# A change to a kernel

A Trainium2 kernel in Tile. Each change is traced through the code before it is run; then its result is given, and at the end why.

## The inputs

The reference program's inputs, by name, type and shape:

~~~text
x: float32 [1, 128, 256]
ctx_768: float32 [1, 12544, 192]
L0_xattn_Wq: float32 [256, 256]
L0_xattn_bq: float32 [256]
L0_xattn_Wk: float32 [192, 256]
L0_xattn_bk: float32 [256]
L0_xattn_Wv: float32 [192, 256]
L0_xattn_bv: float32 [256]
L0_xattn_W1: float32 [256, 512]
L0_xattn_b1: float32 [512]
L0_xattn_W2: float32 [512, 256]
L0_xattn_b2: float32 [256]
L0_attn_c_attn_w: float32 [256, 768]
L0_attn_c_attn_b: float32 [768]
L0_attn_c_proj_w: float32 [256, 256]
L0_attn_c_proj_b: float32 [256]
L0_ffn_Wg: float32 [256, 8]
L0_ffn_bg: float32 [8]
L0_ffn_W1: float32 [8, 256, 1024]
L0_ffn_b1: float32 [8, 1024]
L0_ffn_W2: float32 [8, 1024, 256]
L0_ffn_b2: float32 [8, 256]
L1_xattn_Wq: float32 [256, 1024]
L1_xattn_Wk: float32 [192, 1024]
L1_xattn_Wv: float32 [192, 1024]
L1_xattn_Wo: float32 [1024, 256]
L1_xattn_bo: float32 [256]
L1_attn_W: float32 [256, 256]
L1_ffn_router_kernel_DE: float32 [256, 8]
L1_ffn_kernel_gating_EDF: float32 [8, 256, 512]
L1_ffn_kernel_up_EDF: float32 [8, 256, 512]
L1_ffn_kernel_down_EFD: float32 [8, 512, 256]
~~~

## The kernel

This version passes the check below. Parts that the changes do not touch are left out, as marked.

~~~python
from contextlib import ExitStack
import concourse.bass as bass
import concourse.tile as tile
from concourse import mybir
from concourse.masks import make_identity
from concourse._compat import with_exitstack
F32 = mybir.dt.float32
AF = mybir.ActivationFunctionType
ALU = mybir.AluOpType
AX = mybir.AxisListType
P = 128
D = 256
C = 192
SK = 12544
NH = 16
NE = 8
KB = 512
EPS = 1e-5
ROW_BV, ROW_XB2, ROW_AV, ROW_PROJ, ROW_BO, ROW_BG = 0, 256, 512, 768, 1024, 1280
ROWS = 1288
COL_BQ, COL_BK, COL_XB1, COL_AQK, COL_B1 = 0, 2, 4, 8, 12
COLS = 76
@with_exitstack
def perceiver(ctx: ExitStack, tc: tile.TileContext, a: dict, out: bass.AP):
# ... lines 25 to 40 stand in the diff
        k, n = ap.shape
        t = pool.tile([P, k // P, n], F32, tag=tag or name, name=name)
        nc.sync.dma_start(t, ap.rearrange("(c p) n -> p c n", p=P))
        return t
    def context_weight(pool, name, ap):
        n = ap.shape[1]
        lo = pool.tile([P, n], F32, tag=name + "_lo", name=name + "_lo")
        hi = pool.tile([P, n], F32, tag=name + "_hi", name=name + "_hi")
        nc.sync.dma_start(lo, ap[0:P, :])
        nc.sync.dma_start(hi[0:64, :], ap[P:C, :])
        nc.sync.dma_start(hi[64:P, :], ap[P:C, :])
        return lo, hi
    ident = const.tile([P, P], F32, name="ident")
    make_identity(nc, ident)
    ones = const.tile([P, P], F32, name="ones")
    nc.gpsimd.memset(ones, 1.0)
    headmask = const.tile([P, 8], F32, name="headmask")
    nc.gpsimd.memset(headmask, 1.0)
    nc.gpsimd.affine_select(
        out=headmask, in_=headmask, compare_op=ALU.is_ge, fill=0.0, base=0,
        pattern=[[-16, 8]], channel_multiplier=1,
    )
    nc.gpsimd.affine_select(
# ... lines 64 to 69 stand in the diff
        out=causal, in_=causal, compare_op=ALU.is_ge, fill=-1e10, base=0,
        pattern=[[-1, P]], channel_multiplier=1,
    )
    rank = const.tile([P, NE], F32, name="rank")
    for e in range(NE):
        nc.gpsimd.memset(rank[:, e : e + 1], float(NE - e))
    eps = const.tile([P, 1], F32, name="eps")
    nc.gpsimd.memset(eps, EPS)
    rows = const.tile([1, ROWS], F32, name="rows")
    cols = const.tile([P, COLS], F32, name="cols")
    nc.sync.dma_start(cols, a["cols"])
    nc.sync.dma_start(rows, a["rows"])
    def add_row(ps, off, n, start=False, rows=rows):
        nc.tensor.matmul(ps, ones[0:1, :], rows[0:1, off : off + n], start=start, stop=True)
    def layernorm(x, name):
        stats = small.tile([P, nc.vector.BN_STATS_DIM], F32, tag="bnst", name=name + "_st")
        nc.vector.bn_stats(stats, x)
        mv = small.tile([P, nc.vector.BN_AGGR_DIM], F32, tag="bnmv", name=name + "_mv")
        nc.vector.bn_aggr(mv, stats)
        std = small.tile([P, 1], F32, tag="std", name=name + "_std")
        nc.scalar.activation(std, mv[:, 1:2], AF.Sqrt, bias=eps)
        rstd = small.tile([P, 1], F32, tag="rstd", name=name + "_rstd")
        nc.vector.reciprocal(rstd, std)
        xn = xp.tile([P, D], F32, tag="xn", name=name)
        nc.vector.tensor_scalar(xn, x, mv[:, 0:1], rstd, ALU.subtract, ALU.mult)
        return xn, transposed(xp, xn, 2, name + "T", tag="xnT")
    def transposed(pool, t, n, name, tag):
        tT = pool.tile([P, n, P], F32, tag=tag, name=name)
        for g in range(0, n, 4):
            m = min(4, n - g)
            pt = ps_t(f"{name}_ps{g}")
            for i in range(m):
                nc.tensor.transpose(pt[:, i * P : (i + 1) * P], t[:, (g + i) * P : (g + i + 1) * P], ident)
            nc.vector.tensor_copy(tT[:, g : g + m, :].rearrange("p c n -> p (c n)"), pt[:, : m * P])
        return tT
    def residual(x, ps, name):
        y = xp.tile([P, D], F32, tag="x", name=name)
        nc.vector.tensor_tensor(y, ps, x, ALU.add)
        return y
    def block_diagonal(pool, qT, chunk, qbd):
        nc.vector.tensor_tensor(
            qbd[:, 8 * chunk : 8 * chunk + 8, :],
            qT.unsqueeze(1).to_broadcast([P, 8, P]),
            headmask.unsqueeze(2).to_broadcast([P, 8, P]),
            ALU.mult,
        )
    def normalised(pool, acc, hd, name):
        rden = small.tile([P, NH], F32, tag="rden", name=name + "_rden")
        nc.vector.reciprocal(rden, acc[:, :, hd])
        o = pool.tile([P, NH, hd], F32, tag="o", name=name)
        nc.vector.tensor_tensor(
            o, acc[:, :, 0:hd], rden.unsqueeze(2).to_broadcast([P, NH, hd]), ALU.mult
        )
# ... lines 123 to 257 stand in the diff
        pr = small.tile([P, NE], F32, tag="r_e", name=name + "_e")
        nc.scalar.activation(pr, logits, AF.Exp, bias=nmax)
        tot = small.tile([P, 1], F32, tag="r_tot", name=name + "_tot")
        nc.vector.tensor_reduce(tot, pr, AX.X, ALU.add)
        rtot = small.tile([P, 1], F32, tag="r_rtot", name=name + "_rtot")
        nc.vector.reciprocal(rtot, tot)
        prob = small.tile([P, NE], F32, tag="r_p", name=name + "_p")
        nc.vector.tensor_scalar(prob, pr, rtot, None, ALU.mult)
        best = []
        for i in range(2):
            m = small.tile([P, 1], F32, tag=f"r_m{i}", name=f"{name}_m{i}")
            nc.vector.tensor_reduce(m, prob, AX.X, ALU.max)
            at = small.tile([P, NE], F32, tag=f"r_at{i}", name=f"{name}_at{i}")
            nc.vector.scalar_tensor_tensor(at, prob, m, rank, ALU.is_equal, ALU.mult)
            first = small.tile([P, 1], F32, tag=f"r_first{i}", name=f"{name}_first{i}")
            nc.vector.tensor_reduce(first, at, AX.X, ALU.max)
            oh = small.tile([P, NE], F32, tag=f"r_oh{i}", name=f"{name}_oh{i}")
            nc.vector.tensor_scalar(oh, at, first, None, ALU.is_equal)
            best.append((m, oh))
            if i == 0:
                rest = small.tile([P, NE], F32, tag="r_rest", name=name + "_rest")
                nc.vector.scalar_tensor_tensor(rest, oh, -2.0, prob, ALU.mult, ALU.add)
                prob = rest
        return best
    def combined(best, ws, scale, name):
        w = small.tile([P, NE], F32, tag="r_w", name=name + "_w")
        nc.vector.tensor_scalar(w, best[0][1], ws[0], None, ALU.mult)
        w2 = small.tile([P, NE], F32, tag="r_w2", name=name + "_w2")
        nc.vector.scalar_tensor_tensor(w2, best[1][1], ws[1], w, ALU.mult, ALU.add)
        w3 = small.tile([P, NE], F32, tag="r_w3", name=name + "_w3")
        nc.vector.tensor_scalar(w3, w2, scale, None, ALU.mult)
        return w3
    with tc.tile_pool(name="l0w", bufs=1) as lw:
        xwq = weight(lw, "xwq", a["L0_xattn_Wq"])
        xwk = context_weight(lw, "xwk", a["L0_xattn_Wk"])
        xwv = context_weight(lw, "xwv", a["L0_xattn_Wv"])
        load_context()
        xw1 = weight(lw, "xw1", a["L0_xattn_W1"])
        xw2 = weight(lw, "xw2", a["L0_xattn_W2"])
        caw = weight(lw, "caw", a["L0_attn_c_attn_w"])
        cpw = weight(lw, "cpw", a["L0_attn_c_proj_w"])
        with tc.tile_pool(name="l0x", bufs=1) as work:
            _, xnT = layernorm(x, "ln0")
            pb = ps_mm("bvb_ps")
# ... lines 302 to 308 stand in the diff
                    nc.tensor.matmul(
                        pq[:, :P], xwq[:, c, j * P : (j + 1) * P], xnT[:, c, :], start=(c == 0), stop=(c == 1)
                    )
                qT = work.tile([P, P], F32, tag="qT", name=f"x0_qT{j}", bufs=2)
# ... lines 313 to 323 stand in the diff
                for c in range(2):
                    nc.tensor.matmul(
                        ph[:, f * P : (f + 1) * P], xw1[:, c, f * P : (f + 1) * P], oT[:, c, :],
                        start=(c == 0), stop=(c == 1),
                    )
            hT = work.tile([P, 4, P], F32, name="x0_hT")
            for f in range(4):
                nc.vector.tensor_scalar(
                    hT[:, f, :], ph[:, f * P : (f + 1) * P], cols[:, COL_XB1 + f : COL_XB1 + f + 1], 0.0,
                    ALU.add, ALU.max,
                )
            py = ps_mm("x0_py")
            for f in range(4):
                nc.tensor.matmul(py[:, :D], hT[:, f, :], xw2[:, f, :], start=(f == 0), stop=False)
            add_row(py[:, :D], ROW_XB2, D)
            x = residual(x, py[:, :D], "x1")
        with tc.tile_pool(name="l0a", bufs=1) as work:
            _, xnT = layernorm(x, "ln1")
            qbd = work.tile([P, NH, P], F32, tag="qbd", name="a0_qbd")
            kT = work.tile([P, 2, P], F32, name="a0_kT")
            for j in range(4):
                pq = ps_mm(f"a0_pq{j}")
                for c in range(2):
                    nc.tensor.matmul(
                        pq[:, :P], caw[:, c, j * P : (j + 1) * P], xnT[:, c, :], start=(c == 0), stop=(c == 1)
                    )
                b = cols[:, COL_AQK + j : COL_AQK + j + 1]
                if j < 2:
                    qT = work.tile([P, P], F32, tag="qT", name=f"a0_qT{j}", bufs=2)
                    nc.vector.tensor_scalar(qT, pq[:, :P], b, 0.25, ALU.add, ALU.mult)
                    block_diagonal(work, qT, j, qbd)
                else:
                    nc.scalar.activation(kT[:, j - 2, :], pq[:, :P], AF.Identity, bias=b)
            pv = ps_mm("a0_pv")
            for c in range(2):
                nc.tensor.matmul(pv[:, :D], xnT[:, c, :], caw[:, c, 2 * D : 3 * D], start=(c == 0), stop=False)
            add_row(pv[:, :D], ROW_AV, D)
            v = work.tile([P, NH, 17], F32, name="a0_v")
            nc.gpsimd.memset(v[:, :, 16:17], 1.0)
            nc.vector.tensor_copy(v[:, :, 0:16], pv[:, :D].rearrange("p (h d) -> p h d", d=16))
            acc = work.tile([P, NH, 17], F32, name="a0_acc")
            for g in range(2):
                st = ps_wide(f"a0_s{g}").rearrange("p a (b n) -> p (a b) n", n=P)
                for e in range(8):
                    nc.tensor.matmul(st[:, e, :], qbd[:, 8 * g + e, :], kT[:, g, :], start=True, stop=True)
                sm = work.tile([P, 8, P], F32, tag="sm", name=f"a0_sm{g}", bufs=2)
                nc.vector.tensor_tensor(sm, st, causal.unsqueeze(1).to_broadcast([P, 8, P]), ALU.add)
                nmax = small.tile([P, 8], F32, tag="a_nmax", name=f"a0_nmax{g}")
                nc.vector.tensor_reduce(nmax, sm, AX.X, ALU.max, negate=True)
                sh = work.tile([P, 8, P], F32, tag="sh", name=f"a0_sh{g}", bufs=2)
                nc.vector.tensor_tensor(sh, sm, nmax.unsqueeze(2).to_broadcast([P, 8, P]), ALU.add)
                p = work.tile([P, 8, P], F32, tag="ap", name=f"a0_p{g}", bufs=2)
                nc.scalar.activation(p, sh, AF.Exp)
                pT = transposed(work, p.rearrange("p e n -> p (e n)"), 8, f"a0_pT{g}", tag="apT")
                av = ps_mm(f"a0_av{g}")
                for e in range(8):
                    nc.tensor.matmul(
                        av[:, e * 17 : (e + 1) * 17], pT[:, e, :], v[:, 8 * g + e, :], start=True, stop=True
                    )
                nc.vector.tensor_copy(
                    acc[:, 8 * g : 8 * g + 8, :].rearrange("p h d -> p (h d)"), av[:, : 8 * 17]
                )
            o = normalised(work, acc, 16, "a0_o")
            oT = transposed(work, o, 2, "a0_oT", tag="oT")
            py = ps_mm("a0_py")
            for c in range(2):
                nc.tensor.matmul(py[:, :D], oT[:, c, :], cpw[:, c, :], start=(c == 0), stop=False)
            add_row(py[:, :D], ROW_PROJ, D)
            x = residual(x, py[:, :D], "x2")
    lw = ctx.enter_context(tc.tile_pool(name="l1w", bufs=1))
    wg = weight(lw, "wg", a["L0_ffn_Wg"])
    with tc.tile_pool(name="l0f", bufs=2) as work:
        b2 = work.tile([1, NE * D], F32, name="f0_b2", bufs=1)
        nc.sync.dma_start(b2, a["L0_ffn_b2"].rearrange("(o e) d -> o (e d)", o=1))
        _, xnT = layernorm(x, "ln2")
        pl = ps_mm("f0_pl")
        for c in range(2):
            nc.tensor.matmul(pl[:, :NE], xnT[:, c, :], wg[:, c, :], start=(c == 0), stop=False)
        add_row(pl[:, :NE], ROW_BG, NE)
        best = router(pl[:, :NE], "f0")
        den = small.tile([P, 1], F32, tag="den", name="f0_den")
        nc.vector.tensor_scalar(den, best[0][0], best[1][0], 1e-6, ALU.add, ALU.add)
        rden = small.tile([P, 1], F32, tag="rden1", name="f0_rden")
# ... lines 407 to 414 stand in the diff
                    nc.tensor.matmul(
                        st[:, f, :], w1[:, c, f * P : (f + 1) * P], xnT[:, c, :], start=(c == 0), stop=(c == 1)
                    )
            hb = work.tile([P, 8, P], F32, tag="hb", name=f"f0_hb{e}")
            b1 = cols[:, COL_B1 + 8 * e : COL_B1 + 8 * e + 8]
            nc.vector.tensor_tensor(hb, st, b1.unsqueeze(2).to_broadcast([P, 8, P]), ALU.add)
            hT = work.tile([P, 8, P], F32, tag="hT", name=f"f0_hT{e}")
            nc.scalar.activation(hT, hb, AF.Gelu_apprx_tanh)
            py = ps_mm(f"f0_py{e}")
            for f in range(8):
                nc.tensor.matmul(py[:, :D], hT[:, f, :], w2[:, f, :], start=(f == 0), stop=False)
            add_row(py[:, :D], e * D, D, rows=b2)
            y = xp.tile([P, D], F32, tag="x", name=f"x3_{e}")
            nc.vector.scalar_tensor_tensor(y, py[:, :D], we[:, e : e + 1], x, ALU.mult, ALU.add)
            x = y
    ywq = weight(lw, "ywq", a["L1_xattn_Wq"])
    ywk = context_weight(lw, "ywk", a["L1_xattn_Wk"])
    ywv = context_weight(lw, "ywv", a["L1_xattn_Wv"])
    ywo = weight(lw, "ywo", a["L1_xattn_Wo"])
    awT = weight(lw, "awT", a["L1_attn_WT"])
    wr = weight(lw, "wr", a["L1_ffn_router_kernel_DE"])
    with tc.tile_pool(name="l1x", bufs=1) as work:
        _, xnT = layernorm(x, "ln3")
        qT = work.tile([P, 8, P], F32, name="x1_qT")
        for g in range(2):
            pq = ps_mm(f"x1_pq{g}")
            for i in range(4):
                j = 4 * g + i
                for c in range(2):
                    nc.tensor.matmul(
                        pq[:, i * P : (i + 1) * P], ywq[:, c, j * P : (j + 1) * P], xnT[:, c, :],
                        start=(c == 0), stop=(c == 1),
                    )
# ... lines 448 to 458 stand in the diff
            nc.tensor.matmul(py[:, :D], oT[:, j, :], ywo[:, j, :], start=(j == 0), stop=False)
        add_row(py[:, :D], ROW_BO, D)
        x = residual(x, py[:, :D], "x4")
    with tc.tile_pool(name="l1a", bufs=1) as work:
        xn, xnT = layernorm(x, "ln4")
        pc = ps_mm("a1_pc")
        for c in range(2):
            nc.tensor.matmul(pc[:, :D], ones, awT[:, c, :], start=(c == 0), stop=(c == 1))
        wsum = work.tile([P, D], F32, name="a1_wsum")
        nc.scalar.copy(wsum, pc[:, :D])
        ps = ps_mm("a1_ps")
        for c in range(2):
            nc.tensor.matmul(ps[:, :P], xnT[:, c, :], xnT[:, c, :], start=(c == 0), stop=(c == 1))
        nmax = small.tile([P, 1], F32, tag="s_nmax", name="a1_nmax")
        nc.vector.tensor_reduce(nmax, ps[:, :P], AX.X, ALU.max, negate=True)
        nb = small.tile([P, 1], F32, tag="s_nb", name="a1_nb")
        nc.vector.tensor_scalar(nb, nmax, 1.0 / 16.0, None, ALU.mult)
        ex = work.tile([P, P], F32, name="a1_e")
        nc.scalar.activation(ex, ps[:, :P], AF.Exp, bias=nb, scale=1.0 / 16.0)
        tot = small.tile([P, 1], F32, tag="s_tot", name="a1_tot")
        nc.vector.tensor_reduce(tot, ex, AX.X, ALU.add)
        rtot = small.tile([P, 1], F32, tag="s_rtot", name="a1_rtot")
        nc.vector.reciprocal(rtot, tot)
        pr = work.tile([P, P], F32, name="a1_p")
        nc.vector.tensor_scalar(pr, ex, rtot, None, ALU.mult)
        vac = work.tile([P, P], F32, name="a1_vac")
        nc.vector.scalar_tensor_tensor(vac, pr, 0.01, pr, ALU.is_lt, ALU.mult)
        vs = small.tile([P, 1], F32, tag="s_vs", name="a1_vs")
        nc.vector.tensor_reduce(vs, vac, AX.X, ALU.add)
        sp = work.tile([P, P], F32, name="a1_sp")
        nc.vector.tensor_tensor(sp, pr, vac, ALU.subtract)
        ss = small.tile([P, 1], F32, tag="s_ss", name="a1_ss")
        nc.vector.tensor_reduce(ss, sp, AX.X, ALU.add)
        ss1 = small.tile([P, 1], F32, tag="s_ss1", name="a1_ss1")
        nc.vector.tensor_scalar(ss1, ss, 1e-9, None, ALU.add)
        rs = small.tile([P, 1], F32, tag="s_rs", name="a1_rs")
        nc.vector.reciprocal(rs, ss1)
        spn = work.tile([P, P], F32, name="a1_spn")
        nc.vector.tensor_scalar(spn, sp, rs, None, ALU.mult)
        spT = transposed(work, spn, 1, "a1_spT", tag="spT")
        pa = ps_mm("a1_pa")
        nc.tensor.matmul(pa[:, :D], spT[:, 0, :], xn, start=True, stop=True)
        x = residual(x, pa[:, :D], "x5a")
        vs1 = small.tile([P, 1], F32, tag="s_vs1", name="a1_vs1")
        nc.vector.tensor_scalar(vs1, vs, 0.01, None, ALU.mult)
        y = xp.tile([P, D], F32, tag="x", name="x5")
        nc.vector.scalar_tensor_tensor(y, wsum, vs1, x, ALU.mult, ALU.add)
        x = y
    with tc.tile_pool(name="l1f", bufs=2) as work:
        _, xnT = layernorm(x, "ln5")
        pl = ps_mm("f1_pl")
        for c in range(2):
            nc.tensor.matmul(pl[:, :NE], xnT[:, c, :], wr[:, c, :], start=(c == 0), stop=(c == 1))
        best = router(pl[:, :NE], "f1")
        dif = small.tile([P, 1], F32, tag="dif", name="f1_dif")
        nc.vector.tensor_tensor(dif, best[1][0], best[0][0], ALU.subtract)
        e2 = small.tile([P, 1], F32, tag="e2", name="f1_e2")
        nc.scalar.activation(e2, dif, AF.Exp)
        den = small.tile([P, 1], F32, tag="den", name="f1_den")
        nc.vector.tensor_scalar(den, e2, 1.0, None, ALU.add)
        rden = small.tile([P, 1], F32, tag="rden1", name="f1_rden")
# ... lines 520 to 536 stand in the diff
            fuse = work.tile([P, 4, P], F32, tag="fuse", name=f"f1_fuse{e}")
            nc.vector.tensor_tensor(fuse.rearrange("p f n -> p (f n)"), st[:, 1, :], act, ALU.mult)
            py = ps_mm(f"f1_py{e}")
            for f in range(4):
                nc.tensor.matmul(py[:, :D], fuse[:, f, :], wd[:, f, :], start=(f == 0), stop=(f == 3))
            y = xp.tile([P, D], F32, tag="x", name=f"x6_{e}")
            nc.vector.scalar_tensor_tensor(y, py[:, :D], we[:, e : e + 1], x, ALU.mult, ALU.add)
            x = y
    nc.sync.dma_start(out[0], x)
_AS_GIVEN = [
    "x", "L0_xattn_Wq", "L0_xattn_Wk", "L0_xattn_Wv", "L0_xattn_W1", "L0_xattn_W2",
    "L0_attn_c_attn_w", "L0_attn_c_proj_w", "L0_ffn_Wg", "L0_ffn_W1", "L0_ffn_W2", "L0_ffn_b2",
    "L1_xattn_Wq", "L1_xattn_Wk", "L1_xattn_Wv", "L1_xattn_Wo", "L1_ffn_router_kernel_DE",
    "L1_ffn_kernel_gating_EDF", "L1_ffn_kernel_up_EDF", "L1_ffn_kernel_down_EFD",
]
def kernel(**inputs):
    import numpy as np
    import concourse.bacc as bacc
    from concourse.bass_utils import run_bass_kernel_spmd as run
    i = {k: np.asarray(v) for k, v in inputs.items()}
    lay = {k: i[k] for k in _AS_GIVEN}
    lay["ctxT"] = i["ctx_768"][0].T
    lay["L1_attn_WT"] = i["L1_attn_W"].T
    lay["rows"] = np.concatenate(
        [
            i["L0_xattn_bv"], i["L0_xattn_b2"], i["L0_attn_c_attn_b"][2 * D :], i["L0_attn_c_proj_b"],
            i["L1_xattn_bo"], i["L0_ffn_bg"],
        ]
    ).reshape(1, ROWS)
    lay["cols"] = np.concatenate(
        [
            v.reshape(-1, P)
            for v in (
                i["L0_xattn_bq"], i["L0_xattn_bk"], i["L0_xattn_b1"], i["L0_attn_c_attn_b"][: 2 * D],
                i["L0_ffn_b1"],
# ... lines 572 to 582 left out
    out = nc.dram_tensor("out_0_dram", (1, P, D), F32, kind="ExternalOutput").ap()
# ... lines 584 to 587 left out
~~~

## The check

Each version is built for the chip and then run in the instruction-level simulator with its race detector on. The run must end, and the outputs must be finite and agree with the reference within bounds. A version can fail by a data race, a semaphore race, a deadlock, NaN or inf, wrong values, a read of memory that it has not written, or a refusal by the build. The simulator fills memory that was never written with NaN and refuses most reads of bytes that still belong to an earlier tile. Tile gives a tile its slot at its first write; tiles of one tag take their slots in the order in which the code first writes them, while other ready work may be reordered; a deadlock over slots is found when the kernel is built.

## Change 1, to the kernel above

~~~diff
--- before.py
+++ after.py
@@ -25,16 +25,14 @@
     nc = tc.nc
     const = ctx.enter_context(tc.tile_pool(name="const", bufs=1))
     ctxp = ctx.enter_context(tc.tile_pool(name="ctxp", bufs=1))
-    ffnw = ctx.enter_context(tc.tile_pool(name="ffnw", bufs=2))
     xp = ctx.enter_context(tc.tile_pool(name="xp", bufs=2))
     small = ctx.enter_context(tc.tile_pool(name="small", bufs=4))
     psum = ctx.enter_context(tc.tile_pool(name="psum", bufs=2, space=bass.MemoryType.PSUM))
-    def ps_wide(name):
-        return psum.tile([P, 2, KB], F32, tag="wide", name=name)
-    def ps_t(name):
-        return psum.tile([P, KB], F32, tag="t", name=name)
-    def ps_mm(name):
-        return psum.tile([P, KB], F32, tag="mm", name=name)
+    def ps_s(name):
+        return psum.tile([P, 2, KB], F32, tag="s", name=name)
+    def ps_w(name):
+        return psum.tile([P, KB], F32, tag="w", name=name, bufs=4)
+    ps_wide, ps_t, ps_mm = ps_s, ps_w, ps_w
     x = xp.tile([P, D], F32, tag="x", name="x0")
     nc.sync.dma_start(x, a["x"][0])
     def weight(pool, name, ap, tag=None):
@@ -64,6 +62,11 @@
         out=headmask, in_=headmask, compare_op=ALU.is_ge, fill=0.0, base=15,
         pattern=[[16, 8]], channel_multiplier=-1,
     )
+    parity = const.tile([P, 2], F32, name="parity")
+    for u in range(2):
+        nc.vector.tensor_reduce(
+            parity[:, u : u + 1], headmask.rearrange("p (i u) -> p u i", u=2)[:, u, :], AX.X, ALU.add
+        )
     causal = const.tile([P, P], F32, name="causal")
     nc.gpsimd.memset(causal, 0.0)
     nc.gpsimd.affine_select(
@@ -123,135 +126,204 @@
         return o.rearrange("p h d -> p (h d)")
     NB = (SK + KB - 1) // KB
     ctx_lo, ctx_hi = [], []
+    def width(b):
+        return min(KB, SK - b * KB)
     def load_context():
         for i in range((NB + 1) // 2):
             k0 = i * 2 * KB
             w = min(2 * KB, SK - k0)
             lo = ctxp.tile([P, w], F32, tag=f"ctx_lo{i}", name=f"ctx_lo{i}")
-            hi = ctxp.tile([P, min(KB, w)], F32, tag=f"ctx_hi{i}", name=f"ctx_hi{i}")
+            hi = ctxp.tile([P, w // 2], F32, tag=f"ctx_hi{i}", name=f"ctx_hi{i}")
             nc.sync.dma_start(lo, a["ctxT"][0:P, k0 : k0 + w])
-            for s in range(0, w, KB):
-                n = min(KB, w - s)
-                r = 64 * (s // KB)
-                nc.sync.dma_start(hi[r : r + 64, :n], a["ctxT"][P:C, k0 + s : k0 + s + n])
+            n = min(KB, w)
+            src = a["ctxT"][P:C, k0 : k0 + w].rearrange("c (b r n) -> c b r n", r=2, n=n // 2)
+            for r in range(2):
+                nc.sync.dma_start(
+                    hi[64 * r : 64 * r + 64, :].rearrange("c (b n) -> c b n", n=n // 2), src[:, :, r, :]
+                )
             ctx_lo.append(lo)
             ctx_hi.append(hi)
-    def cross_attention(work, name, hd, head_q, wk, wv, bk=None, bv=None):
-        hpc = P // hd
-        ppc = hpc // 2
-        npair = NH // 2
-        acc = work.tile([P, NH, hd + 1], F32, tag="acc", name=name + "_acc", bufs=1)
-        negmax = [
-            work.tile([P, NH], F32, tag=f"negmax{i}", name=f"{name}_negmax{i}", bufs=1) for i in range(2)
-        ]
-        steps = [(b, p) for b in range(NB) for p in range(npair)]
-        kvs, scores = {}, {}
-        def project(t):
-            b, pair = steps[t]
-            if pair % ppc:
+    def context(b):
+        n = width(b)
+        lo = ctx_lo[b // 2][:, (b % 2) * KB : (b % 2) * KB + n]
+        hi = ctx_hi[b // 2][:, (b % 2) * (KB // 2) : (b % 2) * (KB // 2) + n // 2]
+        return lo, hi, n
+    def project_keys(name, wk, b, j0, evacuate):
+        lo, hi, n = context(b)
+        h = n // 2
+        ps = [ps_w(f"{name}_pk{b}_{j0 + i}") for i in range(2)]
+        def tiled():
+            for i, r in ((0, 0), (1, 1), (0, 1), (1, 0)):
+                js = slice((j0 + i) * P, (j0 + i + 1) * P)
+                nc.tensor.matmul(
+                    ps[i][:, r * h : (r + 1) * h], wk[1][64 * r : 64 * r + 64, js],
+                    hi[64 * r : 64 * r + 64, :], start=(i == r), stop=False, skip_group_check=True,
+                )
+        def whole():
+            for i in range(2):
+                js = slice((j0 + i) * P, (j0 + i + 1) * P)
+                nc.tensor.matmul(
+                    ps[i][:, :n], wk[0][:, js], lo, start=False, stop=True, skip_group_check=True
+                )
+        return tiled, whole, [lambda i=i: evacuate(i, ps[i][:, :n]) for i in range(2)]
+    def project_values(name, wv, b, i0, cs, evacuate):
+        lo, hi, n = context(b)
+        nk = n // P
+        m = cs.stop - cs.start
+        ps = [ps_w(f"{name}_pv{b}_{cs.start}_{i0}_{r}") for r in range(2)]
+        def tiled():
+            for r in range(2):
+                nc.tensor.matmul(
+                    ps[r][:, :m], hi[64 * r : 64 * r + 64, i0 * P : (i0 + 1) * P],
+                    wv[1][64 * r : 64 * r + 64, cs], start=True, stop=False, skip_group_check=True,
+                )
+        def whole():
+            for r in range(2):
+                kc = i0 + r * (nk // 2)
+                nc.tensor.matmul(
+                    ps[r][:, :m], lo[:, kc * P : (kc + 1) * P], wv[0][:, cs],
+                    start=False, stop=True, skip_group_check=True,
+                )
+        return tiled, whole, [lambda r=r: evacuate(i0 + r * (nk // 2), ps[r][:, :m]) for r in range(2)]
+    def cross_attention(work, name, hd, score, units, values):
+        mt = 32 if hd == 16 else 64
+        npt = P // mt
+        no = 4 // npt
+        acc = work.tile([P, NH, hd], F32, tag="acc", name=name + "_acc")
+        den = work.tile([P, NH], F32, tag="den", name=name + "_den")
+        negmax = [work.tile([P, NH], F32, tag=f"negmax{i}", name=f"{name}_negmax{i}") for i in range(2)]
+        steps = [(b, g) for b in range(NB) for g in range(4)]
+        ps, sums, keeps, oTs = {}, {}, {}, {}
+        def scores(t):
+            b, g = steps[t]
+            st = [ps_s(f"{name}_s{t}_{i}") for i in range(2)]
+            score(b, g, st)
+            if g == 0:
+                sums[b] = small.tile([P, NH], F32, tag="sum", name=f"{name}_sum{b}", bufs=3)
+                if b:
+                    keeps[b] = small.tile([P, NH], F32, tag="keep", name=f"{name}_keep{b}", bufs=3)
+            ps[t] = work.tile([P, 4, KB], F32, tag="p", name=f"{name}_p{t}", bufs=2)
+            return st
+        def maxima(t, st, i):
+            b, g = steps[t]
+            n = width(b)
+            now, old = negmax[b % 2], negmax[1 - b % 2]
+            hs = slice(4 * g + 2 * i, 4 * g + 2 * i + 2)
+            if b == 0:
+                nc.vector.tensor_reduce(now[:, hs], st[i][:, :, :n], AX.X, ALU.max, negate=True)
                 return
-            j = pair // ppc
-            n = min(KB, SK - b * KB)
-            nk = n // P
-            lo = ctx_lo[b // 2][:, (b % 2) * KB : (b % 2) * KB + n]
-            r = 64 * (b % 2)
-            hi = ctx_hi[b // 2][r : r + 64, :n]
-            js = slice(j * P, (j + 1) * P)
-            pk = ps_mm(f"{name}_pk{b}_{j}")
-            nc.tensor.matmul(pk[:, :n], wk[0][:, js], lo, start=True, stop=False)
-            nc.tensor.matmul(pk[:, :n], wk[1][r : r + 64, js], hi, start=False, stop=True)
-            kT = work.tile([P, KB], F32, tag="kT", name=f"{name}_kT{b}_{j}", bufs=3)
-            if bk is None:
-                nc.scalar.copy(kT[:, :n], pk[:, :n])
+            mine = small.tile([P, 2], F32, tag="mine", name=f"{name}_mine{t}_{i}")
+            nc.vector.tensor_reduce(mine, st[i][:, :, :n], AX.X, ALU.max, negate=True)
+            nc.vector.tensor_tensor(now[:, hs], mine, old[:, hs], ALU.min)
+        def exponents(t, st, i):
+            b, g = steps[t]
+            n = width(b)
+            for u in range(2):
+                h = 4 * g + 2 * i + u
+                nc.scalar.activation(
+                    ps[t][:, 2 * i + u, :n], st[i][:, u, :n], AF.Exp, bias=negmax[b % 2][:, h : h + 1],
+                    accum_out=sums[b][:, h : h + 1],
+                )
+        def keep(t):
+            b, g = steps[t]
+            if b == 0:
+                return
+            hs = slice(4 * g, 4 * g + 4)
+            fall = small.tile([P, 4], F32, tag="fall", name=f"{name}_fall{t}")
+            nc.vector.tensor_tensor(fall, negmax[b % 2][:, hs], negmax[1 - b % 2][:, hs], ALU.subtract)
+            nc.scalar.activation(keeps[b][:, hs], fall, AF.Exp)
+        def transposes(t):
+            b, g = steps[t]
+            p = ps.pop(t)
+            out = []
+            for kc in range(width(b) // P):
+                pt = ps_w(f"{name}_pt{t}_{kc}")
+                for i in range(4):
+                    nc.tensor.transpose(pt[:, i * P : (i + 1) * P], p[:, i, kc * P : (kc + 1) * P], ident)
+                pT = work.tile([P, KB], F32, tag="pT", name=f"{name}_pT{t}_{kc}", bufs=5)
+                if kc % 2:
+                    nc.scalar.copy(pT, pt)
+                else:
+                    nc.vector.tensor_copy(pT, pt)
+                out.append(pT)
+            return out
+        def attend(t, pTs):
+            b, g = steps[t]
+            o = ps_w(f"{name}_o{t}")
+            for kc, pT in enumerate(pTs):
+                for i in range(4):
+                    r, c = mt * (i % npt), P * (i // npt)
+                    nc.tensor.matmul(
+                        o[r : r + mt, c : c + P], values(b, kc, g, i), pT[:, i * P : (i + 1) * P],
+                        start=(kc == 0 and i < npt), stop=(kc == len(pTs) - 1), skip_group_check=True,
+                    )
+            if g == 0:
+                oTs[b] = work.tile([P, 4 * no, P], F32, tag="oTs", name=f"{name}_oTs{b}", bufs=2)
+            nc.vector.tensor_copy(
+                oTs[b][:, g * no : (g + 1) * no, :].rearrange("p c n -> p (c n)"), o[:, : no * P]
+            )
+        def gather(b):
+            oT = oTs.pop(b)
+            if b:
+                kb = keeps.pop(b)
+                nc.gpsimd.tensor_tensor(acc, acc, kb.unsqueeze(2).to_broadcast([P, NH, hd]), ALU.mult)
+                nc.gpsimd.tensor_tensor(den, den, kb, ALU.mult)
+                nc.gpsimd.tensor_tensor(den, den, sums.pop(b), ALU.add)
             else:
-                nc.scalar.activation(kT[:, :n], pk[:, :n], AF.Identity, bias=cols[:, bk + j : bk + j + 1])
-            pv = ps_mm(f"{name}_pv{b}_{j}")
-            for kc in range(nk):
-                ks = slice(kc * P, (kc + 1) * P)
-                nc.tensor.matmul(pv[:, ks], lo[:, ks], wv[0][:, js], start=True, stop=False)
-                nc.tensor.matmul(pv[:, ks], hi[:, ks], wv[1][r : r + 64, js], start=False, stop=True)
-            v = work.tile([P, 4, hpc, hd + 1], F32, tag="v", name=f"{name}_v{b}_{j}", bufs=3)
-            nc.gpsimd.memset(v[:, :, :, hd : hd + 1], 1.0)
-            src = pv[:, :n].rearrange("p (k h d) -> p k h d", h=hpc, d=hd)
-            if bv is None:
-                nc.vector.tensor_copy(v[:, :nk, :, 0:hd], src)
-            else:
-                for kc in range(nk):
-                    nc.vector.tensor_tensor(
-                        v[:, kc, :, 0:hd], src[:, kc],
-                        bv[:, js].rearrange("p (h d) -> p h d", d=hd), ALU.add,
-                    )
-            kvs[b, j] = (kT, v)
-        def score(t):
-            b, pair = steps[t]
-            n = min(KB, SK - b * KB)
-            kT, _ = kvs[b, pair // ppc]
-            st = ps_wide(f"{name}_s{b}_{pair}")
-            for u in range(2):
-                q, r0, r1 = head_q(2 * pair + u)
-                nc.tensor.matmul(st[:, u, :n], q, kT[r0:r1, :n], start=True, stop=True)
-            scores[t] = st
-        def attend(t):
-            b, pair = steps[t]
-            n = min(KB, SK - b * KB)
-            nk = n // P
-            st = scores.pop(t)
-            _, v = kvs[b, pair // ppc]
-            hs = slice(2 * pair, 2 * pair + 2)
-            now, old = negmax[b % 2], negmax[1 - b % 2]
-            if b == 0:
-                nc.vector.tensor_reduce(now[:, hs], st[:, :, :n], AX.X, ALU.max, negate=True)
-            else:
-                mine = small.tile([P, 2], F32, tag="mine", name=f"{name}_mine{t}")
-                nc.vector.tensor_reduce(mine, st[:, :, :n], AX.X, ALU.max, negate=True)
-                nc.vector.tensor_tensor(now[:, hs], mine, old[:, hs], ALU.min)
-                fall = small.tile([P, 2], F32, tag="fall", name=f"{name}_fall{t}")
-                nc.vector.tensor_tensor(fall, now[:, hs], old[:, hs], ALU.subtract)
-                keep = small.tile([P, 2], F32, tag="keep", name=f"{name}_keep{t}")
-                nc.scalar.activation(keep, fall, AF.Exp)
-            p = work.tile([P, 2, KB], F32, tag="p", name=f"{name}_p{t}", bufs=2)
-            for u in range(2):
-                h = 2 * pair + u
-                nc.scalar.activation(p[:, u, :n], st[:, u, :n], AF.Exp, bias=now[:, h : h + 1])
-            av = ps_mm(f"{name}_av{t}")
-            for u in range(2):
-                pt = ps_t(f"{name}_pt{t}_{u}")
-                for kc in range(nk):
-                    ks = slice(kc * P, (kc + 1) * P)
-                    nc.tensor.transpose(pt[:, ks], p[:, u, ks], ident)
-                pT = work.tile([P, KB], F32, tag="pT", name=f"{name}_pT{t}_{u}", bufs=3)
-                if u == 0:
-                    nc.vector.tensor_copy(pT[:, :n], pt[:, :n])
+                nc.gpsimd.tensor_copy(den, sums.pop(b))
+            for c in range(no):
+                pt = ps_w(f"{name}_ot{b}_{c}")
+                for i in range(4):
+                    nc.tensor.transpose(pt[:, i * P : (i + 1) * P], oT[:, 4 * c + i, :], ident)
+                m = NH // no
+                hs = slice(c * m, (c + 1) * m)
+                src = pt.rearrange("p (h d) -> p h d", h=m)[:, :, 0:hd]
+                if b:
+                    nc.vector.tensor_tensor(acc[:, hs, :], acc[:, hs, :], src, ALU.add)
                 else:
-                    nc.scalar.copy(pT[:, :n], pt[:, :n])
-                e = (2 * pair + u) % hpc
-                for kc in range(nk):
-                    nc.tensor.matmul(
-                        av[:, u * (hd + 1) : (u + 1) * (hd + 1)],
-                        pT[:, kc * P : (kc + 1) * P], v[:, kc, e, :],
-                        start=(kc == 0), stop=(kc == nk - 1),
-                    )
-            if b == 0:
-                nc.vector.tensor_copy(
-                    acc[:, hs, :].rearrange("p h d -> p (h d)"), av[:, : 2 * (hd + 1)]
-                )
-            else:
-                for u in range(2):
-                    h = 2 * pair + u
-                    nc.vector.scalar_tensor_tensor(
-                        acc[:, h, :], acc[:, h, :], keep[:, u : u + 1],
-                        av[:, u * (hd + 1) : (u + 1) * (hd + 1)], ALU.mult, ALU.add,
-                    )
-        project(0)
-        project(1)
-        score(0)
-        for t in range(len(steps)):
-            if t + 2 < len(steps):
-                project(t + 2)
-            if t + 1 < len(steps):
-                score(t + 1)
-            attend(t)
-        return acc
+                    nc.vector.tensor_copy(acc[:, hs, :], src)
+        with tc.manual_schedule():
+            for t in (-2, -1):
+                for tiled, whole, out in units(t):
+                    tiled()
+                    whole()
+                    for e in out:
+                        e()
+            for t in range(-1, len(steps)):
+                st = scores(t + 1) if t + 1 < len(steps) else None
+                us = units(t) if t >= 0 else []
+                for u in us:
+                    u[0]()
+                for u in us:
+                    u[1]()
+                if st:
+                    maxima(t + 1, st, 0)
+                    exponents(t + 1, st, 0)
+                if us:
+                    us[0][2][0]()
+                    us[0][2][1]()
+                if st:
+                    maxima(t + 1, st, 1)
+                    keep(t + 1)
+                for u in us[1:]:
+                    u[2][0]()
+                    u[2][1]()
+                if st:
+                    exponents(t + 1, st, 1)
+                if t < 0:
+                    continue
+                pTs = transposes(t)
+                b, g = steps[t]
+                if g == 0 and b:
+                    gather(b - 1)
+                attend(t, pTs)
+            gather(NB - 1)
+        return acc, den
+    def evacuated(i, dst, src):
+        if i:
+            nc.scalar.copy(dst, src)
+        else:
+            nc.vector.tensor_copy(dst, src)
     def router(logits, name):
         nmax = small.tile([P, 1], F32, tag="r_nmax", name=name + "_nmax")
         nc.vector.tensor_reduce(nmax, logits, AX.X, ALU.max, negate=True)
@@ -302,7 +374,7 @@
             add_row(pb[:, :D], ROW_BV, D, start=True)
             bvb = work.tile([P, D], F32, name="bvb")
             nc.vector.tensor_copy(bvb, pb[:, :D])
-            qbd = work.tile([P, NH, P], F32, tag="qbd", name="x0_qbd")
+            qz = work.tile([P, 2, 2, P], F32, name="x0_qz")
             for j in range(2):
                 pq = ps_mm(f"x0_pq{j}")
                 for c in range(2):
@@ -313,11 +385,59 @@
                 nc.vector.tensor_scalar(
                     qT, pq[:, :P], cols[:, COL_BQ + j : COL_BQ + j + 1], 0.25, ALU.add, ALU.mult
                 )
-                block_diagonal(work, qT, j, qbd)
-            acc = cross_attention(
-                work, "x0", 16, lambda h: (qbd[:, h, :], 0, P), xwk, xwv, bk=COL_BK, bv=bvb
-            )
-            o = normalised(work, acc, 16, "x0_o")
+                for u in range(2):
+                    nc.vector.tensor_scalar(qz[:, j, u, :], qT, parity[:, u : u + 1], None, ALU.mult)
+            kTs, vs = {}, {}
+            def x0_score(b, g, st):
+                n = width(b)
+                for i in range(4):
+                    rs = slice(32 * i, 32 * i + 32)
+                    nc.tensor.matmul(
+                        st[i // 2][:, i % 2, :n], qz[rs, g // 2, g % 2, :], kTs[b][rs, g // 2, :n],
+                        start=True, stop=True,
+                    )
+            def x0_keys(b):
+                kTs[b] = work.tile([P, 2, KB], F32, tag="kT", name=f"x0_kT{b}", bufs=2)
+                def evacuate(j, src):
+                    dst, bias = kTs[b][:, j, : width(b)], cols[:, COL_BK + j : COL_BK + j + 1]
+                    if j:
+                        nc.scalar.activation(dst, src, AF.Identity, bias=bias)
+                    else:
+                        nc.vector.tensor_scalar(dst, src, bias, None, ALU.add)
+                return project_keys("x0", xwk, b, 0, evacuate)
+            def x0_values(b, i0):
+                if i0 == 0:
+                    vs[b] = work.tile([P, 4, D + 16], F32, tag="v", name=f"x0_v{b}", bufs=2)
+                    nc.gpsimd.memset(vs[b][:, :, D:], 0.0)
+                def evacuate(kc, src):
+                    evacuated(kc // (width(b) // P // 2), vs[b][:, kc, 0:D], src)
+                return project_values("x0", xwv, b, i0, slice(0, D), evacuate)
+            def x0_units(t):
+                if t == -2:
+                    return [x0_keys(0), x0_values(0, 0)]
+                if t == -1:
+                    return [x0_values(0, 1)]
+                b, g = t // 4 + 1, t % 4
+                if b == NB or g == 0:
+                    return []
+                if g == 1:
+                    return [x0_keys(b)]
+                return [x0_values(b, g - 2)] if g - 2 < width(b) // (2 * P) else []
+            def x0_v(b, kc, g, i):
+                h = 8 * (g // 2) + 2 * i + g % 2
+                return vs[b][:, kc, 16 * h : 16 * h + 32]
+            acc, den = cross_attention(work, "x0", 16, x0_score, x0_units, x0_v)
+            rden = small.tile([P, NH], F32, tag="rden", name="x0_rden")
+            nc.vector.reciprocal(rden, den)
+            om = work.tile([P, NH, 16], F32, name="x0_om")
+            for g in range(4):
+                hs = slice(4 * g, 4 * g + 4)
+                nc.vector.tensor_tensor(
+                    om.rearrange("p (j i u) d -> p j u i d", j=2, u=2)[:, g // 2, g % 2], acc[:, hs, :],
+                    rden[:, hs].unsqueeze(2).to_broadcast([P, 4, 16]), ALU.mult,
+                )
+            o = work.tile([P, D], F32, name="x0_o")
+            nc.vector.tensor_tensor(o, om.rearrange("p h d -> p (h d)"), bvb, ALU.add)
             oT = transposed(work, o, 2, "x0_oT", tag="oT")
             ph = ps_mm("x0_ph")
             for f in range(4):
@@ -407,8 +527,8 @@
         nc.vector.reciprocal(rden, den)
         we = combined(best, (best[0][0], best[1][0]), rden, "f0")
         for e in range(NE):
-            w1 = weight(ffnw, f"f0_w1_{e}", a["L0_ffn_W1"][e], tag="w1")
-            w2 = weight(ffnw, f"f0_w2_{e}", a["L0_ffn_W2"][e], tag="w2")
+            w1 = weight(work, f"f0_w1_{e}", a["L0_ffn_W1"][e], tag="w1")
+            w2 = weight(work, f"f0_w2_{e}", a["L0_ffn_W2"][e], tag="w2")
             st = ps_wide(f"f0_h{e}").rearrange("p a (b n) -> p (a b) n", n=P)
             for f in range(8):
                 for c in range(2):
@@ -448,11 +568,47 @@
             nc.vector.tensor_scalar(
                 qT[:, 4 * g : 4 * g + 4, :].rearrange("p j n -> p (j n)"), pq, 0.125, None, ALU.mult
             )
-        def head_q(h):
-            r = 64 * (h % 2)
-            return qT[r : r + 64, h // 2, :], r, r + 64
-        acc = cross_attention(work, "x1", 64, head_q, ywk, ywv)
-        o = normalised(work, acc, 64, "x1_o")
+        kTs, vs = {}, {}
+        def x1_score(b, g, st):
+            n = width(b)
+            for i in range(4):
+                rs = slice(64 * (i % 2), 64 * (i % 2) + 64)
+                nc.tensor.matmul(
+                    st[i // 2][:, i % 2, :n], qT[rs, 2 * g + i // 2, :], kTs[b, g][rs, i // 2, :n],
+                    start=True, stop=True,
+                )
+        def x1_keys(b, g):
+            kTs[b, g] = work.tile([P, 2, KB], F32, tag="kT", name=f"x1_kT{b}_{g}", bufs=3)
+            def evacuate(i, src):
+                evacuated(i, kTs[b, g][:, i, : width(b)], src)
+            return project_keys("x1", ywk, b, 2 * g, evacuate)
+        def x1_values(b, s, i0):
+            if i0 == 0:
+                vs[b, s] = work.tile([P, 4, 512], F32, tag="v", name=f"x1_v{b}_{s}", bufs=2)
+            def evacuate(kc, src):
+                evacuated(kc // (width(b) // P // 2), vs[b, s][:, kc, :], src)
+            return project_values("x1", ywv, b, i0, slice(512 * s, 512 * s + 512), evacuate)
+        def x1_units(t):
+            if t == -2:
+                return [x1_keys(0, 0), x1_values(0, 0, 0)]
+            if t == -1:
+                return [x1_keys(0, 1), x1_values(0, 0, 1)]
+            out = []
+            b, g = (t + 2) // 4, (t + 2) % 4
+            if b < NB:
+                out.append(x1_keys(b, g))
+                if t % 2 < width(b) // (2 * P):
+                    out.append(x1_values(b, g // 2, t % 2))
+            return out
+        def x1_v(b, kc, g, i):
+            h = 4 * (g % 2) + i
+            return vs[b, g // 2][:, kc, 64 * h : 64 * h + 64]
+        acc, den = cross_attention(work, "x1", 64, x1_score, x1_units, x1_v)
+        rden = small.tile([P, NH], F32, tag="rden", name="x1_rden")
+        nc.vector.reciprocal(rden, den)
+        om = work.tile([P, NH, 64], F32, name="x1_om")
+        nc.vector.tensor_tensor(om, acc, rden.unsqueeze(2).to_broadcast([P, NH, 64]), ALU.mult)
+        o = om.rearrange("p h d -> p (h d)")
         oT = transposed(work, o, 8, "x1_oT", tag="oT")
         py = ps_mm("x1_py")
         for j in range(8):
@@ -520,17 +676,21 @@
         nc.vector.reciprocal(rden, den)
         we = combined(best, (1.0, e2), rden, "f1")
         for e in range(NE):
-            gu = ffnw.tile([P, 2, 2, 512], F32, tag="w1", name=f"f1_gu{e}")
-            nc.sync.dma_start(gu[:, 0], a["L1_ffn_kernel_gating_EDF"][e].rearrange("(c p) f -> p c f", p=P))
-            nc.sync.dma_start(gu[:, 1], a["L1_ffn_kernel_up_EDF"][e].rearrange("(c p) f -> p c f", p=P))
-            wd = weight(ffnw, f"f1_wd{e}", a["L1_ffn_kernel_down_EFD"][e], tag="w2")
+            def place(i, c, n):
+                i += 3 * (e % 4)
+                return ctxp.tile([P, c, n], F32, tag=f"ctx_lo{i}", name=f"f1_w{e}_{i}")
+            gu = [place(0, 2, 512), place(1, 2, 512)]
+            for i, k in enumerate(("gating", "up")):
+                nc.sync.dma_start(gu[i], a[f"L1_ffn_kernel_{k}_EDF"][e].rearrange("(c p) f -> p c f", p=P))
+            wd = place(2, 4, D)
+            nc.sync.dma_start(wd, a["L1_ffn_kernel_down_EFD"][e].rearrange("(c p) f -> p c f", p=P))
             st = ps_wide(f"f1_h{e}")
             for i in range(2):
                 for f in range(4):
                     fs = slice(f * P, (f + 1) * P)
                     for c in range(2):
                         nc.tensor.matmul(
-                            st[:, i, fs], gu[:, i, c, fs], xnT[:, c, :], start=(c == 0), stop=(c == 1)
+                            st[:, i, fs], gu[i][:, c, fs], xnT[:, c, :], start=(c == 0), stop=(c == 1)
                         )
             act = work.tile([P, 512], F32, tag="act", name=f"f1_act{e}")
             nc.scalar.activation(act, st[:, 0, :], AF.Silu)
~~~

### Trace

1. Hunks in order.
- Pools: `ffnw` goes. PSUM tags become "s" (2 banks, bufs 2) and "w" (1 bank, bufs 4).
- `parity` [P,2] is reduced from `headmask`.
- `load_context`: `hi` becomes [P, w//2], with key halves on partition halves.
- New `project_keys`, `project_values`, and a `cross_attention` under `manual_schedule`.
- Layer 0: `qz`, row-tiled `x0_score`, `x0_units`, and `bv` added after normalising.
- FFN0 weights move to `work`.
- Layer 1: `x1_score`, `x1_units`, `x1_v`.
- FFN1 weights reuse tags `ctx_lo0` to `ctx_lo11`.

2. PSUM space. 2×2 + 4×1 = 8 banks, exactly the 8 available.

3. Context layout. NB = 25, and block 24 has width 256. For w=1024, `hi[64r:64r+64]` column b·256+m holds key b·512+r·256+m. For w=256, n=256 and `hi` is [P,128], one block. `context(b)` slices `n // 2` columns at (b%2)·256, which matches both cases.

4. `project_keys` accumulation. The issue order is (0,0) start, (1,1) start, (0,1), (1,0). In `ps[0]`, (0,0) clears the bank's bits on all four quadrants. (0,1) then meets clear bits on columns h:2h and overwrites. `whole` adds onto columns 0:n, all set. `ps[1]` mirrors this. The Trainium skill, "PSUM — Partial Sum Buffer", gives this idiom for disjoint columns, so the arithmetic holds.

Do two row tiles write one bank? Yes: (0,0) reads partitions 0:64 and (0,1) reads 64:128, both into `ps[0]`. Only (1,1) stands between them, and it goes to another bank. No wait on (0,0) is written. `skip_group_check=True` names the accumulation-group check. Whether it also covers row tiles is not printed. The alternating order shows the author knew of the hazard, but order alone is not a completion wait. This stays open as a possible conflict.

5. `project_values`. Row tile r writes `ps[r]`, a tile of its own, with `start=True`. `whole` adds chunk kc = i0 + r·(nk//2). For nk=4, `hi` half r, columns i0·128, is key r·256+i0·128, which is chunk i0+2r. For nk=2, i0=0 gives chunks 0 and 1. Keys agree on both operands.

6. `x0_score`. `st[i]` is one tile of two banks. i=0 (rows 0:32) writes `st[0][:,0]`, and i=1 (rows 32:64) writes `st[0][:,1]`. Each index u spans 512 fp32, a whole bank, so the four row tiles hit four banks. i=3 has operands at partition 96. The Trainium skill, "TensorE: Matmul & The Clock Gate", lists 0/32/64/96 as tile positions for rows and columns. The same covers `o[96:128]` in `attend`.

7. Head mapping, layer 0. `headmask[p,e]` is 1 for p in 16e..16e+15, so `parity[p,u]` is 1 where (p//16)%2 = u. Rows 32i..32i+32 of chunk g//2, masked by g%2, select head 8(g//2)+2i+g%2. `x0_v` uses the same h. Its 32-column slice for h=15 is 240:272, whose tail `vs[b][:, :, D:]` is memset to 0.

`attend` puts head i on partitions 32i..32i+32, columns 0:128, with `start` for all four i at kc=0, each on its own quadrant. After `gather`, `pt` column g·128+32i+d viewed with h=16 gives index 4g+i and width 32, and `0:hd` drops the neighbour's 16. `om` viewed "(j i u)" at [g//2, g%2] restores head 8j+2i+u. Adding `bvb` afterwards is exact because the weights sum to 1.

8. Layer 1 `attend`. mt=64, npt=2, no=2. i=0,1 start on partitions 0:64 and 64:128, columns 0:128. i=2,3 write columns 128:256 without start, onto cleared bits, and overwrite. `oTs` chunk 2g+(i//2) transposes to head 4g+i at width 64. `gather` with m=8 reads chunks 4c..4c+3, heads 8c..8c+7. This matches `x1_score` (chunk 2g+i//2, rows 64·(i%2)) and `x1_v`.

9. Running maximum. `negmax[b%2][:, hs]` is written at step t+1 and overwrites block b−2's values, whose last reader `keep` ran four steps earlier. `keep(t+1)` follows both `maxima`. `sums[b]` gets each column once by `accum_out`. Whether that output starts from zero each time the Trainium skill does not say. `gather(b-1)` runs at t=4b, after `scores(4b)` opened `sums[b]` at t=4b−1. Two are live, and bufs is 3. `gather(0)` copies into `acc` and `den` before any read.

10. PSUM slots in fixed order. "s": `scores(t+1)` takes both slots, and the previous pair was freed by `exponents` in the prior trip. "w": layer 1 units take 4 tiles, all evacuated before `transposes`. Each `pt` is copied at once. `gather` and `attend` free theirs by an add or a copy directly after. At most 4 are needed.

11. SBUF slots.
- `p` bufs 2: p(t+1) is written while p(t) awaits `transposes(t)`, and p(t−1) is already read.
- `pT` bufs 5, four per trip: the next trip's copies wait on `attend(t)`, which precedes their transposes on TensorE.
- `oTs` bufs 2: `gather(b-1)` precedes `attend(4b)`.
- Layer 0 `kT(b)` is written at t=4(b−1)+1 and first scored at t=4b−1. `v(b)` is written at t=4b−2 and 4b−1, when v(b−2) is finished. For b=24, `g - 2 < 1` admits only i0=0, giving chunks 0 and 1.
- Layer 1 `kT` for step t+2 is written at t, with steps t+1 and t+2 live in 3 slots.
- Layer 1 `v`: (0,1) is written at t=0,1 and (1,0) at t=2,3, into the slot of (0,0), last read by `attend(1)`. Two slots suffice. For b=24, t=94 and t=96 write i0=0, and t=95 and 97 skip.

No cycle appears.

12. SBUF space, layer 1 attention, bytes per partition. Context: lo 12·4096+1024 = 50176, hi 12·2048+512 = 25088. `lw`: `ywq` 8192, `ywk` 8192, `ywv` 8192, `ywo` 8192, `awT` 2048, small rest, about 35000. `work`: `qT` 4096, `acc` 4096, `p` 16384, `pT` 10240, `oTs` 8192, `kT` 12288, `v` 16384, `om` 4096, `oT` 4096, about 80100. `xp` 6144, `const` about 7200, `small` a few KiB. The total is near 208800 against about 212800 usable, a margin of roughly 4 KiB. In `l0f`, `work` holds 32768 + 16384 + 8192 = 57344, less than 80100.

13. FFN1 `place`. Indices run 0 to 11, and each tile is 4096 bytes, equal to the `ctx_lo` slot. With bufs 1, expert e+4 waits for expert e's matmuls. Each tile is filled whole by its DMA before use.

14. Engines. The GpSimd operations in `gather` touch SBUF only, on the same partitions. VectorE adds take one PSUM input each.

15. Weighing. Values, first writes and slot counts close at the quoted lines. The riskiest access is (0,1) in `project_keys`, a second row tile into `ps[0]`. The interleaved order keeps same-bank writes from being adjacent, and (0,1) shares its row group with (1,1), so it queues behind that matmul. Matmuls complete in program order, so (1,1) ends after (0,0). That likely closes step 4. The thin SBUF margin ranks second. The forecast is a pass, with a bank conflict as the main risk.

Verdict before the run: it passes the check (chance of passing: 62 in 100).

### Result

The version failed with a data race.

~~~text
PsumBankConflict: PSUM bank conflict (core 0): PE WRITE(x0_pk0_0_238) and the earlier PE WRITE(x0_pk0_0_238) both use PSUM bank 0, partitions 0-31, and nothing orders them: the earlier instruction is PE instruction #8 and engine PE is only synchronized with PE instructions through #3. PSUM collision: two Tensor Engine matmuls from different row tiles (stationary operands at SBUF partitions 0 and 64, tiling mode 64x128) write the same PSUM bank quadrant (partitions 0-127 and 0-127) without ordering. The PE array runs different row tiles of one tiling mode concurrently; on trn2 this is NRT error 1004 (PSUM_COLLISION) at 4 or more fp32 columns per matmul and silently wrong sums at 1-2 columns.
Prior Instruction I-244 :  PE Matmult wait:S[DMAHW3_49]>=32 out=[dt.float32@x0_pk0_0_238_set:[[512, 128], [1, 256]]] in=[dt.float32@ctx_hi0_122_set:[[512, 64], [1, 256]], dt.float32@xwk_hi_112_set:[[256, 64], [1, 128]]] start_tensor_calc=True stop_tensor_calc=False tile_size=(64, 128) tile_position=(0, 0) 
Current Instruction I-246 :  PE Matmult out=[dt.float32@x0_pk0_0_238_set+256:[[512, 128], [1, 256]]] in=[dt.float32@ctx_hi0_122_set+32768:[[512, 64], [1, 256]], dt.float32@xwk_hi_112_set+16384:[[256, 64], [1, 128]]] start_tensor_calc=False stop_tensor_calc=False tile_size=(64, 128) tile_position=(64, 0) 
~~~

## Trying a fix

Step 4 named this conflict and step 15 wrongly dismissed it: I-244 and I-246 are (0,0) and (0,1) in `project_keys`, row tiles 0 and 64, both into `x0_pk0_0`. `ps[1]` repeats it. Each key half needs its own bank, as `project_values` does.

~~~diff
--- before.py
+++ after.py
@@ -154,17 +154,20 @@
         ps = [ps_w(f"{name}_pk{b}_{j0 + i}") for i in range(2)]
         def tiled():
-            for i, r in ((0, 0), (1, 1), (0, 1), (1, 0)):
+            for i, r in ((0, 0), (0, 1), (1, 0), (1, 1)):
                 js = slice((j0 + i) * P, (j0 + i + 1) * P)
                 nc.tensor.matmul(
-                    ps[i][:, r * h : (r + 1) * h], wk[1][64 * r : 64 * r + 64, js],
-                    hi[64 * r : 64 * r + 64, :], start=(i == r), stop=False, skip_group_check=True,
+                    ps[r][:, i * h : (i + 1) * h], wk[1][64 * r : 64 * r + 64, js],
+                    hi[64 * r : 64 * r + 64, :], start=(i == 0), stop=False, skip_group_check=True,
                 )
         def whole():
-            for i in range(2):
+            for i, r in ((0, 0), (0, 1), (1, 0), (1, 1)):
                 js = slice((j0 + i) * P, (j0 + i + 1) * P)
                 nc.tensor.matmul(
-                    ps[i][:, :n], wk[0][:, js], lo, start=False, stop=True, skip_group_check=True
-                )
-        return tiled, whole, [lambda i=i: evacuate(i, ps[i][:, :n]) for i in range(2)]
+                    ps[r][:, i * h : (i + 1) * h], wk[0][:, js], lo[:, r * h : (r + 1) * h],
+                    start=False, stop=True, skip_group_check=True,
+                )
+        return tiled, whole, [
+            lambda r=r: evacuate(r, ps[r][:, :n].rearrange("p (i m) -> p i m", i=2)) for r in range(2)
+        ]
     def project_values(name, wv, b, i0, cs, evacuate):
         lo, hi, n = context(b)
@@ -399,10 +402,13 @@
             def x0_keys(b):
                 kTs[b] = work.tile([P, 2, KB], F32, tag="kT", name=f"x0_kT{b}", bufs=2)
-                def evacuate(j, src):
-                    dst, bias = kTs[b][:, j, : width(b)], cols[:, COL_BK + j : COL_BK + j + 1]
-                    if j:
-                        nc.scalar.activation(dst, src, AF.Identity, bias=bias)
-                    else:
-                        nc.vector.tensor_scalar(dst, src, bias, None, ALU.add)
+                def evacuate(r, src):
+                    h = width(b) // 2
+                    for j in range(2):
+                        dst = kTs[b][:, j, r * h : (r + 1) * h]
+                        bias = cols[:, COL_BK + j : COL_BK + j + 1]
+                        if r:
+                            nc.scalar.activation(dst, src[:, j, :], AF.Identity, bias=bias)
+                        else:
+                            nc.vector.tensor_scalar(dst, src[:, j, :], bias, None, ALU.add)
                 return project_keys("x0", xwk, b, 0, evacuate)
             def x0_values(b, i0):
@@ -580,6 +586,7 @@
         def x1_keys(b, g):
             kTs[b, g] = work.tile([P, 2, KB], F32, tag="kT", name=f"x1_kT{b}_{g}", bufs=3)
-            def evacuate(i, src):
-                evacuated(i, kTs[b, g][:, i, : width(b)], src)
+            def evacuate(r, src):
+                h = width(b) // 2
+                evacuated(r, kTs[b, g][:, :, r * h : (r + 1) * h], src)
             return project_keys("x1", ywk, b, 2 * g, evacuate)
         def x1_values(b, s, i0):
~~~

Bank `ps[r]` now receives only row tile 64r before the full-array matmuls. The start at i=0 clears its bits, i=1 overwrites disjoint columns, and `whole` adds to both. Two column runs of h fill at most 512 words, and each evacuation restores key order. Tile counts are unchanged, and the build already passed. The new views and two more full-array matmuls per unit are small risks; a later fault that this early stop hid weighs more. Chance of passing: 80 in 100.

The patched version passed the check.

The run confirms that one row tile per bank before the full-array matmuls clears the conflict; the patched version was not run on a chip. The patch cures the fault and keeps both row tiles. It issues two full-array matmuls per weight chunk instead of one, and layer 0 evacuates each key unit in four instructions instead of two. The cause's "Each key half needs its own bank" is too strict: a completion wait would also order the writes.

## Why change 1 failed

The Trainium skill, "PSUM — Partial Sum Buffer", decides it: software must synchronize two row tiles of one tiling mode that write one bank and quadrant. That page gives error 1004 on trn2 for such writes at 4 or more fp32 columns per matmul; each of the two in the message writes 256. Before the change, each `pk` took the 128-row `wk[0][:, js]` and a single 64-row tile, `wk[1][r : r + 64, js]`, so no second row tile wrote its bank.

The trace in hindsight. Step 4 found the pair and said "order alone is not a completion wait". Step 15 then wrongly judged it likely closed: "(0,1) shares its row group with (1,1), so it queues behind that matmul."

That assumed (0,1) starts only after (0,0) has completed. The Trainium skill, "TensorE: Matmul & The Clock Gate", has matmuls start in order and end in order, but lets the drain of one overlap the fill of the next. Queuing behind (1,1) is therefore not a wait for its completion, and an ordered end does not hold back a later start.

Step 4 cited the PSUM page for the accumulation bits and left out its row-tile rule, which decides the case. The result answers its open question: `skip_group_check=True` did not silence this check.

The SBUF margin ranked second was no fault, since the version built. Steps 5 and 6, which give each row tile a bank of its own in `project_values` and `x0_score`, hold.

To carry over. When a change splits matmuls into row tiles, list for each PSUM bank the start partitions of the operands that write it. Two row tiles of one tiling mode in one bank and quadrant need separate banks or quadrants, or a completion wait or an explicit drain between them; disjoint columns, or a row-tile matmul into another bank issued in between, do not order them.
